# A change to a kernel

A Trainium2 kernel in raw Bass. Each change is traced through the code before it is run; then its result is given, and at the end why.

## The inputs

From the reference program:

~~~python
kernel_name = 'mk_seq_preln_d1_jaxref_r8_a25073'
_drawn_inputs = setup_inputs
def setup_inputs(seed: int=0):
    np.random.seed(seed)
    _w = jnp.asarray
    def _L0_attn_setup():
        import jax, jax.numpy as jnp
        import numpy as np
        N_HEADS = 16
        N_KV_HEADS = 4
        HEAD_DIM = 128
        D_MODEL = 256
        SINK = 4
        WINDOW = 32
        B, T = (2, 256)
        def _sink_window_mask(t: int) -> jnp.ndarray:
            pos = jnp.arange(t)
            q = pos[:, None]
            k = pos[None, :]
            return (k <= q) & ((k < SINK) | (k >= q - WINDOW + 1))
        def _masked_softmax(scores: jnp.ndarray, mask: jnp.ndarray) -> jnp.ndarray:
            floor = jnp.finfo(scores.dtype).min
            ms = jnp.where(mask, scores, floor)
            row_max = jnp.max(ms, axis=-1, keepdims=True)
            row_max = jnp.where(jnp.isfinite(row_max), row_max, jnp.zeros_like(row_max))
            ex = jnp.exp(ms - row_max) * mask.astype(scores.dtype)
            denom = jnp.maximum(jnp.sum(ex, axis=-1, keepdims=True), 1e-09)
            return ex / denom
        key = jax.random.key(seed)
        k0, k1, k2, k3, k4 = jax.random.split(key, 5)
        s = 1.0 / np.sqrt(D_MODEL)
        return {'x': jax.random.normal(k0, (B, T, D_MODEL), dtype=jnp.float32), 'wq': jax.random.normal(k1, (N_HEADS * HEAD_DIM, D_MODEL), dtype=jnp.float32) * s, 'wk': jax.random.normal(k2, (N_KV_HEADS * HEAD_DIM, D_MODEL), dtype=jnp.float32) * s, 'wv': jax.random.normal(k3, (N_KV_HEADS * HEAD_DIM, D_MODEL), dtype=jnp.float32) * s, 'wo': jax.random.normal(k4, (D_MODEL, N_HEADS * HEAD_DIM), dtype=jnp.float32) * s}
    _L0_attn_in = _L0_attn_setup()
    def _L0_ffn_setup():
        import jax, jax.numpy as jnp
        import numpy as np
        QMAX = 127.0
        QMIN = -128.0
        key = jax.random.key(seed)
        k1, k2, k3 = jax.random.split(key, 3)
        B, N, D, O = (4, 512, 256, 256)
        x = jax.random.normal(k1, (B, N, D), dtype=jnp.float32)
        weight = jax.random.normal(k2, (O, D), dtype=jnp.float32)
        bias = jax.random.normal(k3, (O,), dtype=jnp.float32)
        return {'x': x, 'weight': weight, 'bias': bias}
    _L0_ffn_in = _L0_ffn_setup()
    _d = {'L0_attn_x': _L0_attn_in['x'], 'L0_attn_wq': _L0_attn_in['wq'], 'L0_attn_wk': _L0_attn_in['wk'], 'L0_attn_wv': _L0_attn_in['wv'], 'L0_attn_wo': _L0_attn_in['wo'], 'L0_ffn_weight': _L0_ffn_in['weight'], 'L0_ffn_bias': _L0_ffn_in['bias']}
    _x0 = _d['L0_attn_x']
    _d['L0_attn_x'] = jax.random.normal(jax.random.fold_in(jax.random.key(seed), 1), (16, 256, 256), dtype=_x0.dtype)
    del _x0
    return _d
def setup_inputs(seed=0):
    import zlib
    import numpy as np
    out = dict(_drawn_inputs(seed))
    spreads = {}
    factors = {}
    for name, (base, spread) in spreads.items():
        noise = np.random.default_rng([zlib.crc32(name.encode()), seed]).standard_normal(out[name].shape)
        drawn = base * np.exp(spread * noise) if base else spread * noise
        out[name] = jnp.asarray(drawn.astype(out[name].dtype))
    for name, factor in factors.items():
        out[name] = (out[name] * factor).astype(out[name].dtype)
    return out
~~~

## The kernel

This version passes the check below. Parts that the changes do not touch are left out, as marked.

~~~python
from contextlib import ExitStack
import concourse.bass as bass
from concourse import mybir
F32 = mybir.dt.float32
F16 = mybir.dt.float16
BF16 = mybir.dt.bfloat16
I32 = mybir.dt.int32
ALU = mybir.AluOpType
ACT = mybir.ActivationFunctionType
AX = mybir.AxisListType
B, T, D = 16, 256, 256
H, KV, HD = 16, 4, 128
NT = 9
STEP, WIN, KEYS = 28, 32, 64
# ... lines 15 to 19 left out
BANK_Q = (0, 1)
BANK_S = (2, 3)
BANK_PT = 2
BANK_F = 3
# ... lines 24 to 36 left out
def build(nc, x_d, wq_d, wk_d, wv_d, wo_d, wf_d, bias_d, mask_d, idh_d, idb_d, idf_d, out_d):
    with ExitStack() as ctx:
        def sb(name, shape, dt):
            return ctx.enter_context(nc.sbuf_tensor(name, shape, dt))
        def sem(name):
            return ctx.enter_context(nc.semaphore(name))
        X = sb("X", [128, 2 * B, D], F32)
# ... lines 44 to 54 left out
        big = sb("big", [128, KV, 1024], F32)
        pool16 = sb("pool16", [128, 8192], F16)
        wo32 = pool16[:, :].bitcast(F32).rearrange("p (g n) -> p g n", g=KV)
        small = sb("small", [128, 2, 1024], F32)
        wf = sb("wf", [128, 2, D], F32)
        wfr = sb("wfr", [128, 2, D], F32)
        wfi = sb("wfi", [128, 2, D], BF16)
        ones = sb("ones", [128, 128], F32)
# ... lines 63 to 69 stand in the diff
        osc = sb("osc", [128, 1], F32)
        ft = sb("ft", [128, 8], F32)
        cst = sb("cst", [128, 4], F32)
        st = sb("st", [128, 2, 2, 6], F32)
        mv = sb("mv", [128, 2, 2, 2], F32)
        rs = sb("rs", [128, 2, 2, 2], F32)
        xn = sb("xn", [128, 2, D], F32)
        xhl = sb("xhl", [128, 2, 2, D], F16)
# ... lines 78 to 82 left out
        VW = [VW0[:, :, :, :],
# ... lines 84 to 89 left out
        E = sb("E", [128, 2, NT, KEYS], F32)
# ... lines 91 to 105 left out
        ps = ctx.enter_context(nc.psum_tensor("ps", [128, 8, 512], F32))
# ... lines 107 to 109 left out
        ld_x = [sem(f"ld_x{b}") for b in range(B)]
        ld_q = [sem(f"ld_q{g}") for g in range(KV)]
        ld_o = [sem(f"ld_o{g}") for g in range(KV)]
        ld_k, ld_v, ld_mask = sem("ld_k"), sem("ld_v"), sem("ld_mask")
        ld_idf, ld_idh, ld_idb = sem("ld_idf"), sem("ld_idh"), sem("ld_idb")
        ld_wf, ld_b = sem("ld_wf"), sem("ld_b")
        vd = [sem(f"vd{p}") for p in range(2)]
        vw = [[sem(f"vw{i}{p}") for p in range(2)] for i in range(2)]
        out = [sem("out0"), sem("out1")]
        wf_ps = sem("wf_ps")
        xt_ps, k_ps, v_ps, q_ps = sem("xt_ps"), sem("k_ps"), sem("v_ps"), sem("q_ps")
        s_ps, pt_ps, o_ps, out_ps = sem("s_ps"), sem("pt_ps"), sem("o_ps"), sem("out_ps")
        ft_ps, fm_ps = sem("ft_ps"), sem("fm_ps")
        ln_h = sem("ln_h")
        k_h, v_h, q_h, expd = sem("k_h"), sem("v_h"), sem("q_h"), sem("expd")
        p_h, o_h = sem("p_h"), sem("o_h")
        f_t, f_ya = sem("f_t"), sem("f_ya")
        cst_ok, ln_st, ln_xn, xt_ok = sem("cst_ok"), sem("ln_st"), sem("ln_xn"), sem("xt_ok")
        osc_ok, esc_ok = sem("osc_ok"), sem("esc_ok")
        k_l, v_l, q_l = sem("k_l"), sem("v_l"), sem("q_l")
        s_m, s_mx, p_r = sem("s_m"), sem("s_mx"), sem("p_r")
        pt_ok, o_l = sem("pt_ok"), sem("o_l")
        f_x2, f_st, f_xn, f_s, f_xr, f_xq = (sem("f_x2"), sem("f_st"), sem("f_xn"), sem("f_s"),
                                             sem("f_xr"), sem("f_xq"))
        f_y, f_z, wf_s, p_dve = sem("f_y"), sem("f_z"), sem("wf_s"), sem("p_dve")
        z_ok, ld_z = sem("z_ok"), sem("ld_z")
        ln_rs, ln_l, s_d, p_n, p_l = (sem("ln_rs"), sem("ln_l"), sem("s_d"),
                                            sem("p_n"), sem("p_l"))
# ... lines 138 to 144 stand in the diff
        w_am = {n: sem(f"w_am_{n}") for n in TILES}
        w_all = {n: sem(f"w_all_{n}") for n in SCALES}
# ... lines 147 to 153 stand in the diff
            if name[0] == "q":
                return big[:, int(name[1]), :].rearrange("p (k r) -> p k r", k=2)
            return small[:, "kv".index(name), :].rearrange("p (k r) -> p k r", k=2)
        def w_loaded(name):
            return {"k": ld_k, "v": ld_v}.get(name) or (ld_o if name[0] == "o" else ld_q)[int(name[1])]
        def w_views(name, j):
            if name[0] == "o":
                h0 = 4 * int(name[1])
                dst = [WoT[:, h0:h0 + 4, l, :] for l in range(2)]
                js = slice(0, 4) if j is None else slice(2 * j, 2 * j + 2)
                return w_tile(name)[:, js, :], dst[0][:, js, :], dst[1][:, js, :], 6
            wt, at = {"k": (WkT, 0), "v": (WvT, 0)}.get(name) or (WqT, 512 * int(name[1]))
            n0, n1 = (0, 512) if j is None else (256 * j, 256 * j + 256)
            return (w_tile(name)[:, :, n0:n1], wt[:, :, 0, at + n0:at + n1], wt[:, :, 1, at + n0:at + n1], SCALES[name])
        def all_sums(name):
            return banks[BANK_O[1]][:, SCALES[name]:SCALES[name] + 1]
# ... lines 170 to 173 left out
        wq_v = wq_d.rearrange("(k p) (g r) -> g p k r", p=128, g=KV)
        wo_v = wo_d.rearrange("(g h p) d -> g p h d", p=128, g=KV)
        b_v = bass.AP(bias_d.tensor, bias_d.offset, [[0, 128], [1, D]])
        def q_views(p, f):
            src = bass.AP(ps, 512 * BANK_Q[f], [[4096, 128], [256, 2], [STEP, NT], [1, 32]])
            dst = [bass.AP(Qs, ((p * 2 + l) * NT * 128) + 64 * f, [[4 * NT * 128, 128], [32, 2], [128, NT], [1, 32]])
                   for l in range(2)]
            return src, dst
        def k_bank(b, f):
            return BANK_F if (b, f) == (0, 0) else BANK_KV
        def k_views(b, f):
            src = bass.AP(ps, 512 * k_bank(b, f), [[4096, 128], [256, 2], [STEP, 8], [1, KEYS - 4]])
            snk = bass.AP(ps, 512 * k_bank(b, f), [[4096, 128], [256, 2], [0, 8], [1, 4]])
            return src, snk, [Kw[:, b % 2, 2 * f:2 * f + 2, l] for l in range(2)]
# ... lines 188 to 209 left out
        def _(sp):
            def load_x(b):
                sp.dma_start(X[:, 2 * b:2 * b + 2, :], x_v[b]).then_inc(ld_x[b], 16)
            def v_windows(b):
                p = b % 2
                if b > 1:
                    for i in range(2):
                        sp.wait_ge(vw[i][p], 64 * (b // 2))
                for t in range(2):
                    sp.wait_ge(v_l, 2 * b + t + 1)
                    sp.dma_start(kept[p, 128 * t:128 * t + 128], Vn[:, t, :, :]).then_inc(vd[p], 16)
                if b > 1:
                    sp.wait_ge(o_ps, 8 * (b - 1))
                elif b == 1:
                    for g in range(KV):
                        sp.wait_ge(w_l[f"q{g}"], 2)
                    sp.dma_start(VW[1][64:128, :, 1, :], VW[0][64:128, :, 1, :]).then_inc(ld_z, 16)
                sp.wait_ge(vd[p], 32 * (b // 2 + 1))
                at_b = kept.offset + p * T * 1024
                for i in range(2):
                    for ls, row in ((slice(0, 2), 0), (slice(0, 1), 64)):
                        n = 512 * ls.stop
                        sinks = bass.AP(kept.tensor, at_b, [[1024, 4], [0, 4], [1, n]])
                        keys = bass.AP(kept.tensor, at_b + 4 * i * STEP * 1024, [[1024, KEYS - 4], [STEP * 1024, 4], [1, n]])
                        to = VW[p][:, 4 * i:4 * i + 4, ls, :].rearrange("p w l n -> p w (l n)")
                        sp.dma_start(to[row:row + 4], sinks).then_inc(vw[i][p], 16)
                        sp.dma_start(to[row + 4:row + KEYS], keys).then_inc(vw[i][p], 16)
            def store(b):
                p = b % 2
                sp.wait_ge(f_o, 2 * b + 2)
# ... lines 240 to 255 stand in the diff
            sp.dma_start(wf[:, :, :], wf_d.rearrange("(t p) d -> p t d", p=128)).then_inc(ld_wf, 16)
            sp.dma_start(brow[:, :], b_v).then_inc(ld_b, 16)
            sp.dma_start(idf[:, :], idf_d).then_inc(ld_idf, 16)
            load_x(3)
            load_x(4)
            v_windows(1)
            load_x(5)
            for b in range(2, B):
# ... lines 264 to 269 left out
            sp.wait_ge(f_zp, 2)
            sp.dma_start(out_v[B - 2], yo[:, B % 2]).then_inc(out[B % 2], 16)
            sp.wait_ge(f_z, 1)
            sp.dma_start(out_v[B - 1][:, 0, :], yo[:, (B - 1) % 2, 0, :]).then_inc(out[(B - 1) % 2], 16)
            sp.wait_ge(out[0], 16 * (B // 2))
            sp.wait_ge(out[1], 16 * (B // 2 + 1))
        @block.tensor
        def _(pe):
            def scale_sums(name):
                tiles = [n for n in TILES if n[0] == "o"] if name == "o" else [name]
                if name == "k":
                    pe.wait_ge(cst_ok, 3)
                else:
                    pe.wait_ge(w_s[SUMS_ORDER[SUMS_ORDER.index(name) - 1]], 1)
                for i, n in enumerate(tiles):
                    pe.wait_ge(w_am[n], 1)
                    a = pe.matmul(all_sums(name), small_ones[:, :], am[:, AM[n]:AM[n] + 1],
                                  start=(i == 0), stop=(i == len(tiles) - 1))
                a.then_inc(w_all[name], 1)
# ... lines 289 to 298 left out
            def k_fill(b, f):
                if b == 0:
                    pe.wait_ge(w_l["k"], f + 1)
# ... lines 302 to 310 left out
            def v_fill(b, t):
                if b == 0:
                    pe.wait_ge(w_l["v"], 2)
                n = 0
                for k in range(2):
                    for xl, wl in PAIRS:
                        n += 1
                        a = pe.matmul(banks[v_bank(b, t)][:, :], xT[:, b % 2, k, xl, t * 128:t * 128 + 128], WvT[:, k, wl, :],
                                      start=(n == 1), stop=(n == 6))
                a.then_inc(v_ps, 1)
            def q_fill(u, f):
# ... lines 322 to 324 left out
                if b == 0:
                    pe.wait_ge(w_l[f"q{g}"], f + 1)
# ... lines 327 to 339 left out
            def scores(u):
# ... lines 341 to 345 left out
                for c, (s0, s1) in enumerate(CHUNKS):
                    if u == NU - 1:
                        pe.wait_ge(s_m, u)
                    elif c == 0 and u > 1:
# ... lines 350 to 361 left out
            def f_free(t):
# ... lines 363 to 365 left out
                elif t == 2:
                    pe.wait_ge(v_l, 4)
                elif t == 8:
                    pe.wait_ge(wf_s, 13)
                elif g == 3 and b + 2 < B:
                    pe.wait_ge(xt_ok, b + 3)
                elif at(9, t) is not None:
                    pe.wait_ge(f_t, at(9, t) + 1)
                elif at(10, t) is not None and t < NU - 2:
                    pe.wait_ge(f_y, 2 * at(10, t) + 2)
            def kv_fill(t):
# ... lines 377 to 380 left out
                elif t == 1:
# ... lines 382 to 384 left out
                elif t == 2:
                    pe.wait_ge(k_l, 3)
                    v_fill(1, 0)
                    pe.wait_ge(s_m, t + 1)
                    v_fill(1, 1)
                else:
# ... lines 391 to 394 left out
                    (v_fill if kind else k_fill)(b + 1, n)
            def p_transpose(u):
# ... lines 397 to 400 left out
                elif u == NU - 1:
# ... lines 402 to 408 left out
            def pv(u, j):
# ... lines 410 to 418 left out
                elif u > NU - 3:
                    pe.wait_ge(o_l, 2 * u + j - 3)
                elif u:
                    pe.wait_ge(o_l, 2 * u + j - 1)
                elif j == 1:
                    pe.wait_ge(w_s["o"], 1)
# ... lines 425 to 431 left out
            def out_proj(u):
# ... lines 433 to 435 left out
                if b == 0:
                    pe.wait_ge(w_l[f"o{g}"], 2)
# ... lines 438 to 471 left out
            def ffn_mm(b):
# ... lines 473 to 477 left out
                elif b == B - 3:
# ... lines 479 to 496 left out
            def ffn_weights():
                v = half(BANK_F, BF16)[:, 0:512].rearrange("p (k o) -> p k o", k=2)
                pe.wait_ge(wf_s, 12)
                pe.wait_ge(ld_idb, 16)
                pe.wait_ge(s_m, 9)
                for k in range(2):
                    for t in range(2):
                        a = pe.transpose(v[:, k, t * 128:t * 128 + 128], wfi[:, t, k * 128:k * 128 + 128], idb[:, :])
                a.then_inc(wf_ps, 1)
# ... lines 506 to 528 stand in the diff
                back, more = t > 1, b + 1 < B
                last, mm = at(9, t), at(10, t)
                scores(t)
                if back:
                    pv(t - 2, 0)
                    pv(t - 2, 1)
                q_fill(t + 1, 0)
# ... lines 536 to 542 stand in the diff
                    x_transpose(b + 2)
                if t == 8:
                    ffn_weights()
                if last is not None:
                    ffn_t(last)
                if mm is not None:
                    ffn_mm(mm)
# ... lines 550 to 555 stand in the diff
            q_fill(u + 1, 1)
            pv(u - 2, 0)
            pv(u - 2, 1)
            p_transpose(u - 1)
            scores(u + 1)
            out_proj(u - 3)
            pv(u - 1, 0)
            pv(u - 1, 1)
# ... lines 564 to 576 left out
            ffn_last(0)
            ffn_last(1)
        @block.scalar
        def _(act):
            def weight_squares(name):
                act.wait_ge(w_loaded(name), 16)
                src, hi, _, _ = w_views(name, None)
                act.activation(hi, src, ACT.Square, accum_out=am[:, AM[name]:AM[name] + 1]).then_inc(w_am[name], 1)
# ... lines 585 to 592 stand in the diff
                act.wait_ge(ln_xn, 2 * b + 2)
                if b:
                    act.wait_ge(xt_ps, b)
                act.activation(xhl[:, :, 0, :], xn[:, :, :], ACT.Copy).then_inc(ln_h, 1)
            def k_high(b, f):
                src, snk, dst = k_views(b, f)
                act.wait_ge(k_ps, 2 * b + f + 1)
                act.activation(dst[0][:, :, :, 4:KEYS], src, ACT.Copy)
# ... lines 601 to 606 left out
            def q_high(u, f):
                src, dst = q_views(u % 2, f)
                act.wait_ge(q_ps, 2 * u + f + 1)
                act.activation(dst[0], src, ACT.Copy).then_inc(q_h, 1)
            def exps(u):
# ... lines 612 to 615 left out
                act.activation(E[:, p], Sm[:, p], ACT.Exp, scale=esc[:, u % KV:u % KV + 1]).then_inc(expd, 1)
# ... lines 617 to 623 left out
            def ffn_t_evac(b):
# ... lines 625 to 627 left out
                src = bass.AP(ps, 512 * (BANK_PT if b == B - 2 else BANK_F), [[4096, 128], [1, 256]]).bitcast(BF16)
                act.activation(xqT[:, :, :], src.rearrange("p (k t) -> p k t", k=2), ACT.Copy).then_inc(f_t, 1)
# ... lines 630 to 634 left out
            def ffn_scaled(b):
                act.wait_ge(fm_ps, b + 1)
                act.wait_ge(f_o, 2 * b - 1)
                for t in range(2):
                    act.activation(y[:, t, :], fm_view(b, t), ACT.Copy, scale=fx[b % 2][:, 2 + t:3 + t]).then_inc(f_ya, 1)
# ... lines 640 to 647 left out
                act.activation(PP[:, p, :, 0, :], Pn[:, p], ACT.Copy).then_inc(p_h, 1)
            def o_high(u, j):
                src, cols = o_view(u, j)
                if j == 0 and u < 2:
                    act.wait_ge(w_l[f"o{u}"], 2)
                act.wait_ge(o_ps, 2 * u + j + 1)
                if j == 0 and u > 1:
                    act.wait_ge(out_ps, u - 1)
# ... lines 656 to 684 stand in the diff
                p_high(t - 1)
                if back:
                    o_high(t - 2, 0)
                    o_high(t - 2, 1)
                q_high(t + 1, 0)
# ... lines 690 to 695 stand in the diff
                    v_high(1, 0)
                    v_high(1, 1)
                elif more:
                    kind, n = KV_TILE[g]
                    (v_high if kind else k_high)(b + 1, n)
                if g == 3 and b + 2 < B:
# ... lines 702 to 707 stand in the diff
                if t == 2 or (g == 1 and t > 1 and b + 2 < B):
                    ln_split(b + 2)
                if 1 <= t <= 3:
                    weight_high(f"o{t}")
            u = NU - 2
            p_high(u - 1)
            q_high(u + 1, 0)
            q_high(u + 1, 1)
# ... lines 716 to 737 left out
        def _(dve):
            def ln_stats(b):
                p = b % 2
                dve.wait_ge(ld_x[b], 16)
                for t in range(2):
                    dve.bn_stats(st[:, p, t, :], X[:, 2 * b + t, :]).then_inc(ln_st, 1)
                    dve.wait_ge(ln_st, 4 * b + 2 * t + 1)
                    dve.bn_aggr(mv[:, p, t, :], st[:, p, t, :]).then_inc(ln_st, 1)
            def ln_norm(b):
# ... lines 747 to 750 left out
                for t in range(2):
                    dve.tensor_scalar(xn[:, t, :], X[:, 2 * b + t, :], mv[:, p, t, 0:1], rs[:, p, t, 0:1],
                                      ALU.subtract, ALU.mult).then_inc(ln_xn, 1)
            def k_low(b, f):
                src, snk, dst = k_views(b, f)
                dve.wait_ge(k_h, 2 * b + f + 1)
                dve.tensor_tensor(dst[1][:, :, :, 4:KEYS], src, dst[0][:, :, :, 4:KEYS], ALU.subtract)
                dve.tensor_tensor(dst[1][:, :, :, 0:4], snk, dst[0][:, :, :, 0:4], ALU.subtract).then_inc(k_l, 1)
            def v_low(b, t):
                dve.wait_ge(v_h, 2 * b + t + 1)
                dve.tensor_tensor(Vn[:, t, 1, :], banks[v_bank(b, t)][:, :], Vn[:, t, 0, :], ALU.subtract).then_inc(v_l, 1)
            def q_low(u, f):
# ... lines 763 to 775 stand in the diff
                p = u % 2
                dve.wait_ge(expd, u + 1)
                dve.tensor_reduce(sm[:, p, :], E[:, p], AX.X, ALU.add).then_inc(p_r, 1)
                dve.wait_ge(p_r, 3 * u + 1)
                dve.tensor_scalar(sg[:, p, :], sm[:, p, :], 1e-9, 1.0 / P_UP, ALU.max, ALU.mult).then_inc(p_r, 1)
                dve.wait_ge(p_r, 3 * u + 2)
                dve.reciprocal(rr[:, p, :], sg[:, p, :]).then_inc(p_r, 1)
            def o_low(u, j):
                src, cols = o_view(u, j)
                dve.wait_ge(o_h, 2 * u + j + 1)
                dve.scalar_tensor_tensor(OT[:, u % 2, 1, :, cols], src, 1.0 / P_UP, OT[:, u % 2, 0, :, cols],
                                         ALU.mult, ALU.subtract).then_inc(o_l, 1)
            def ffn_residual(b):
                x2 = X[:, 2 * b:2 * b + 2, :]
                dve.wait_ge(out_ps, KV * b + 4)
                if b == 0:
                    dve.wait_ge(osc_ok, 1)
                dve.scalar_tensor_tensor(x2, banks[BANK_OUT][:, :].rearrange("p (t d) -> p t d", t=2), osc[:, 0:1],
                                         x2, ALU.mult, ALU.add).then_inc(f_x2, 1)
            def ffn_stats(b):
                dve.wait_ge(f_x2, b + 1)
                for t in range(2):
                    dve.bn_stats(st2[:, t, :], X[:, 2 * b + t, :]).then_inc(f_st, 1)
                    dve.wait_ge(f_st, 4 * b + 2 * t + 1)
                    dve.bn_aggr(mv2[:, t, :], st2[:, t, :]).then_inc(f_st, 1)
            def ffn_norm(b):
                dve.wait_ge(f_rs, 2 * b + 2)
                for t in range(2):
                    dve.tensor_scalar(xn2[:, t, :], X[:, 2 * b + t, :], mv2[:, t, 0:1], rs2[:, t, 0:1],
                                      ALU.subtract, ALU.mult).then_inc(f_xn, 1)
                dve.wait_ge(f_xn, 2 * b + 2)
                dve.tensor_reduce(fx[b % 2][:, 0:2], xn2[:, :, :], AX.X, ALU.max, apply_absolute_value=True).then_inc(f_s, 1)
                dve.wait_ge(f_s, 3 * b + 1)
                dve.tensor_scalar(fx[b % 2][:, 2:4], fx[b % 2][:, 0:2], 1.0 / 127.0, 1e-12, ALU.mult, ALU.max).then_inc(f_s, 1)
                dve.wait_ge(f_s, 3 * b + 2)
                dve.reciprocal(fx[b % 2][:, 4:6], fx[b % 2][:, 2:4]).then_inc(f_s, 1)
            def ffn_quant(b):
                dve.wait_ge(f_s, 3 * b + 3)
                for t in range(2):
                    dve.tensor_scalar(xr[:, t, :], xn2[:, t, :], fx[b % 2][:, 4 + t:5 + t], MAGIC, ALU.mult, ALU.add).then_inc(f_xr, 1)
# ... lines 816 to 818 left out
                dve.tensor_scalar(xq[:, :, :], xr[:, :, :], MAGIC, 127.0, ALU.subtract, ALU.min).then_inc(f_xq, 1)
            def ffn_out(b):
# ... lines 821 to 823 left out
                for t in range(2):
                    dve.scalar_tensor_tensor(y[:, t, :], fm_view(b, t), fx[b % 2][:, 2 + t:3 + t],
                                             wsrow[:, :], ALU.mult, ALU.mult).then_inc(f_y, 1)
            def last_residual(t):
                x2 = X[:, 2 * (B - 1) + t, :]
                dve.wait_ge(out_ps, NU + t)
                dve.scalar_tensor_tensor(x2, out_view(B - 1, t), osc[:, 0:1], x2, ALU.mult, ALU.add).then_inc(f_x2, 1)
# ... lines 831 to 834 left out
            def last_quant(t):
                f, n = fx[(B - 1) % 2], 3 * (B - 1 + t)
                dve.wait_ge(f_rs, 2 * (B + t))
                dve.tensor_scalar(xn2[:, t, :], X[:, 2 * (B - 1) + t, :], mv2[:, t, 0:1], rs2[:, t, 0:1],
                                  ALU.subtract, ALU.mult).then_inc(f_xn, 1)
                dve.wait_ge(f_xn, 2 * (B - 1) + t + 1)
                dve.tensor_reduce(f[:, t:t + 1], xn2[:, t, :], AX.X, ALU.max, apply_absolute_value=True).then_inc(f_s, 1)
                dve.wait_ge(f_s, n + 1)
                dve.tensor_scalar(f[:, 2 + t:3 + t], f[:, t:t + 1], 1.0 / 127.0, 1e-12, ALU.mult, ALU.max).then_inc(f_s, 1)
# ... lines 844 to 846 left out
                dve.tensor_scalar(xr[:, t, :], xn2[:, t, :], f[:, 4 + t:5 + t], MAGIC, ALU.mult, ALU.add).then_inc(f_xr, 1)
                dve.wait_ge(f_xr, 2 * (B - 1) + t + 1)
                dve.wait_ge(ft_ps, B - 1)
                dve.tensor_scalar(xq[:, t, :], xr[:, t, :], MAGIC, 127.0, ALU.subtract, ALU.min).then_inc(f_xq, 1)
            def last_out(t):
                dve.wait_ge(fm_ps, B + t)
                dve.wait_ge(f_xq, B + t)
                dve.scalar_tensor_tensor(xr[:, t, :], fm_view(B - 1, t), fx[(B - 1) % 2][:, 2 + t:3 + t],
                                         wsrow[:, :], ALU.mult, ALU.mult).then_inc(f_y, 1)
# ... lines 856 to 879 stand in the diff
                dve.wait_ge(w_s[f"q{g}"], 2)
                dve.tensor_scalar(esc[:, g:g + 1], dn[:, g:g + 1], dn[:, 4:5], 1.0 / (HD ** 0.5), ALU.mult, ALU.mult).then_inc(esc_ok, 1)
            def weight_low(name, js=(0, 1)):
                whole = len(js) == 2
                src, hi, lo, c = w_views(name, None if whole else js[0])
                dve.wait_ge(w_h[name], js[-1] + 1)
                dve.scalar_tensor_tensor(lo, src, up[:, c:c + 1], hi, ALU.mult, ALU.subtract).then_inc(w_l[name], len(js))
            def x_evac(b):
                dve.wait_ge(xt_ps, b + 1)
                dve.tensor_copy(xT[:, b % 2].rearrange("p k l t -> p (k l t)"), half(BANK_F, F16)).then_inc(xt_ok, 1)
            def ffn_weight_scale():
                f = ft
                dve.wait_ge(ld_wf, 16)
                dve.tensor_reduce(f[:, 2:4], wf[:, :, :], AX.X, ALU.max, apply_absolute_value=True).then_inc(wf_s, 1)
# ... lines 894 to 896 left out
                dve.tensor_scalar(f[:, 4:6], f[:, 2:4], 1.0 / 127.0, None, ALU.mult).then_inc(wf_s, 1)
                dve.wait_ge(wf_s, 3)
                dve.scalar_tensor_tensor(f[:, 6:8], f[:, 4:6], -128.0, f[:, 2:4], ALU.mult, ALU.add).then_inc(wf_s, 1)
# ... lines 900 to 902 left out
                dve.scalar_tensor_tensor(f[:, 4:6], f[:, 6:8], 1.0 / 127.0, f[:, 4:6], ALU.mult, ALU.add).then_inc(wf_s, 1)
                dve.wait_ge(wf_s, 6)
                dve.reciprocal(f[:, 6:8], f[:, 4:6]).then_inc(wf_s, 1)
            def ffn_weight_round():
# ... lines 907 to 909 left out
                for t in range(2):
                    dve.tensor_scalar(diag[:, t, :], idf[:, :], f[:, 4 + t:5 + t], None, ALU.mult).then_inc(wf_s, 1)
                for t in range(2):
                    dve.tensor_scalar(wfr[:, t, :], wf[:, t, :], f[:, 6 + t:7 + t], MAGIC, ALU.mult, ALU.add).then_inc(wf_s, 1)
                dve.wait_ge(wf_s, 11)
                dve.tensor_scalar(wfi[:, :, :], wfr[:, :, :], MAGIC, 127.0, ALU.subtract, ALU.min).then_inc(wf_s, 1)
            def ffn_weights():
                dve.wait_ge(wf_ps, 1)
                dve.tensor_copy(WfT[:, :, :], half(BANK_F, BF16)[:, 0:512].rearrange("p (k o) -> p k o", k=2)).then_inc(wf_s, 1)
                dve.wait_ge(wf_ps, 2)
                dve.tensor_copy(wsrow[:, :], banks[0][:, 0:256]).then_inc(wf_s, 1)
            dve.memset(cst[:, 0:2], 1e-5).then_inc(cst_ok, 1)
            dve.memset(cst[:, 2:4], -0.5).then_inc(cst_ok, 1)
            dve.memset(small_ones[:, :], 2.0 ** -10).then_inc(cst_ok, 1)
            dve.memset(ones[:, :], 1.0).then_inc(cst_ok, 1)
            dve.memset(VW[0][64:128, :, 1, :].bitcast(F32), 0.0).then_inc(z_ok, 1)
# ... lines 926 to 965 stand in the diff
                    o_low(t - 2, 0)
                    o_low(t - 2, 1)
                q_low(t + 1, 0)
                probs(t)
                q_low(t + 1, 1)
# ... lines 971 to 980 stand in the diff
                    v_low(1, 0)
                    v_low(1, 1)
                elif more:
                    kind, n = KV_TILE[g]
                    (v_low if kind else k_low)(b + 1, n)
                if mm is not None:
                    ffn_out(mm)
                if t == 8:
# ... lines 989 to 993 left out
                if quant is not None:
                    ffn_quant(quant)
                if g == 0 and b + 2 < B:
                    ln_stats(b + 2)
                if t == 2 or (g == 1 and t > 1 and b + 2 < B):
                    ln_norm(b + 2)
                if t == 5:
                    ffn_weight_scale()
# ... lines 1002 to 1014 stand in the diff
            probs(u + 1)
            p = (u + 1) % 2
            dve.wait_ge(p_r, 3 * NU)
            dve.wait_ge(p_l, NU - 2)
            dve.tensor_tensor(Pn[:, p], E[:, p], rr[:, p, :].unsqueeze(2).to_broadcast([128, NT, KEYS]),
                              ALU.mult).then_inc(p_dve, 1)
            o_low(u - 1, 0)
            dve.wait_ge(p_h, NU)
            dve.tensor_tensor(PP[:, p, :, 1, :], Pn[:, p], PP[:, p, :, 0, :], ALU.subtract).then_inc(p_dve, 1)
# ... lines 1024 to 1039 left out
        def _(pool):
            def ln_rstd(b):
                p = b % 2
                pool.wait_ge(ln_st, 4 * b + 4)
                pool.tensor_tensor(rs[:, p, :, 1], mv[:, p, :, 1], cst[:, 0:2], ALU.add).then_inc(ln_rs, 1)
                pool.wait_ge(ln_rs, 2 * b + 1)
                pool.tensor_tensor(rs[:, p, :, 0], rs[:, p, :, 1], cst[:, 2:4], ALU.pow).then_inc(ln_rs, 1)
            def ln_low(b):
                pool.wait_ge(ln_h, b + 1)
                pool.tensor_tensor(xhl[:, :, 1, :], xn[:, :, :], xhl[:, :, 0, :], ALU.subtract).then_inc(ln_l, 1)
            def f_rstd(b):
                pool.wait_ge(f_st, 4 * b + 4)
# ... lines 1052 to 1067 stand in the diff
                pool.tensor_tensor(Sm[:, p], Sm[:, p], mx[:, p, :].unsqueeze(2).to_broadcast([128, NT, KEYS]),
                                   ALU.subtract).then_inc(s_d, 1)
            def p_norm(u):
                p = u % 2
                pool.wait_ge(p_r, 3 * u + 3)
                if u > 1:
                    pool.wait_ge(p_l, u - 1)
                else:
                    pool.wait_ge(w_l["kv"[u]], 2)
                pool.tensor_tensor(Pn[:, p], E[:, p], rr[:, p, :].unsqueeze(2).to_broadcast([128, NT, KEYS]),
                                   ALU.mult).then_inc(p_n, 1)
            def p_low(u):
                p = u % 2
                pool.wait_ge(p_h, u + 1)
                pool.tensor_tensor(PP[:, p, :, 1, :], Pn[:, p], PP[:, p, :, 0, :], ALU.subtract).then_inc(p_l, 1)
            def add_bias(b, to):
                pool.wait_ge(ld_b, 16)
                if b > 1:
                    pool.wait_ge(out[b % 2], 16 * (b // 2))
                return pool.tensor_tensor(yo[:, b % 2], to, brow[:, :].unsqueeze(1).to_broadcast([128, 2, D]), ALU.add)
            def ffn_store(b):
                pool.wait_ge(f_y, 2 * b + 2)
                add_bias(b, y[:, :, :]).then_inc(f_o, 1)
                pool.wait_ge(f_o, 2 * b + 1)
                pool.tensor_tensor(yo[:, b % 2], yo[:, b % 2], X[:, 2 * b:2 * b + 2, :], ALU.add).then_inc(f_o, 1)
# ... lines 1093 to 1120 stand in the diff
                    f_rstd(done)
                if g == 0 and b + 2 < B:
                    ln_rstd(b + 2)
            p_low(NU - 3)
            s_shift(NU - 2)
            p_norm(NU - 2)
            s_shift(NU - 1)
            p_low(NU - 2)
# ... lines 1129 to 1131 left out
            add_bias(B - 2, X[:, 2 * (B - 2):2 * (B - 1), :]).then_inc(f_xb, 1)
# ... lines 1133 to 1138 left out
            add_bias(B - 1, X[:, 2 * (B - 1):2 * B, :]).then_inc(f_xb, 1)
            pool.wait_ge(f_ya, 2)
            pool.tensor_tensor(y[:, :, :], y[:, :, :], wsrow[:, :].unsqueeze(1).to_broadcast([128, 2, D]), ALU.mult).then_inc(f_zp, 1)
# ... lines 1142 to 1144 left out
def constants(np):
    m = np.full((128, NT, KEYS), -1.0e38, np.float32)
    for s in range(NT):
        k0 = STEP * max(s - 1, 0)
        for i in range(32):
            q = STEP * s + i
            keys = list(range(4)) + list(range(k0, k0 + 60))
# ... lines 1152 to 1157 left out
def kernel(**inputs):
# ... lines 1159 to 1168 left out
    for name, a, dt in given:
        arrays[f"in_{name}"] = a
        args.append(nc.dram_tensor(f"in_{name}", a.shape, dt, kind="ExternalInput").ap())
# ... lines 1172 to 1175 left out
~~~

## The check

Each version is built for the chip and then run in the instruction-level simulator with its race detector on. The run must end, and the outputs must be finite and agree with the reference within bounds. A version can fail by a data race, a semaphore race, a deadlock, NaN or inf, wrong values, a read of memory that it has not written, or a refusal by the build. The simulator fills memory that was never written with NaN and refuses most reads of bytes that still belong to an earlier tile.

## Change 1, to the kernel above

~~~diff
--- before.py
+++ after.py
@@ -63,7 +63,6 @@
         small_ones = sb("small_ones", [128, 128], F32)
         diag = sb("diag", [128, 2, 128], F32)
         am = sb("am", [128, 10], F32)
-        amx = sb("amx", [128, 7], F32)
         up = sb("up", [128, 7], F32)
         dn = sb("dn", [128, 7], F32)
         esc = sb("esc", [128, KV], F32)
@@ -138,7 +137,6 @@
         f_rs, f_o, f_xb, f_zp = sem("f_rs"), sem("f_o"), sem("f_xb"), sem("f_zp")
         TILES = ["k", "v"] + [f"q{g}" for g in range(KV)] + [f"o{g}" for g in range(KV)]
         AM = {"q0": 0, "q1": 1, "q2": 2, "q3": 3, "k": 4, "v": 5, "o0": 6, "o1": 7, "o2": 8, "o3": 9}
-        MAXIMA = ("v", "q2", "q3")
         SCALES = {"q0": 0, "q1": 1, "q2": 2, "q3": 3, "k": 4, "v": 5, "o": 6}
         SUMS_ORDER = ("k", "q0", "v", "q1", "q2", "q3", "o")
         SCALE_OPS = 3
@@ -147,7 +145,7 @@
         w_s = {n: sem(f"w_s_{n}") for n in SCALES}
         w_h = {n: sem(f"w_h_{n}") for n in TILES}
         w_l = {n: sem(f"w_l_{n}") for n in TILES}
-        w_c = {n: sem(f"w_c_{n}") for n in ("v", "q2", "q3", "o1", "o2", "o3")}
+        w_c = {n: sem(f"w_c_{n}") for n in ("v", "o1", "o2", "o3")}
         def w_tile(name):
             if name[0] == "o":
                 return wo32[:, int(name[1]), :].rearrange("p (h d) -> p h d", h=4)
@@ -240,16 +238,16 @@
                 sp.dma_start(out_v[b], yo[:, p]).then_inc(out[p], 16)
             load_x(0)
             sp.dma_start(w_tile("k"), wk_v).then_inc(ld_k, 16)
+            sp.dma_start(w_tile("q0"), wq_v[0]).then_inc(ld_q[0], 16)
             sp.dma_start(idh[:, :], idh_d).then_inc(ld_idh, 16)
             sp.dma_start(w_tile("v"), wv_v).then_inc(ld_v, 16)
-            sp.dma_start(w_tile("q0"), wq_v[0]).then_inc(ld_q[0], 16)
             sp.dma_start(w_tile("q1"), wq_v[1]).then_inc(ld_q[1], 16)
             sp.dma_start(mask[:, :, :], mask_d).then_inc(ld_mask, 16)
             load_x(1)
             sp.dma_start(w_tile("q2"), wq_v[2]).then_inc(ld_q[2], 16)
+            sp.dma_start(w_tile("q3"), wq_v[3]).then_inc(ld_q[3], 16)
             for g in range(KV):
                 sp.dma_start(w_tile(f"o{g}"), wo_v[g]).then_inc(ld_o[g], 16)
-            sp.dma_start(w_tile("q3"), wq_v[3]).then_inc(ld_q[3], 16)
             load_x(2)
             v_windows(0)
             sp.dma_start(idb[:, :], idb_d).then_inc(ld_idb, 16)
@@ -506,23 +504,23 @@
                 pe.wait_ge(q_l, 2 * 9 + 1)
                 pe.matmul(banks[0][:, 0:256], ones[:, :], diag[:, :, :].rearrange("p t o -> p (t o)"),
                           start=True, stop=True).then_inc(wf_ps, 1)
+            scale_sums("k")
+            scale_sums("q0")
             pe.wait_ge(ld_idh, 16)
-            scale_sums("k")
             x_transpose(0)
-            scale_sums("q0")
-            scale_sums("v")
             pe.wait_ge(xt_ok, 1)
             k_fill(0, 0)
+            scale_sums("v")
             q_fill(0, 0)
             q_fill(0, 1)
-            v_fill(0, 0)
             scores(0)
             scale_sums("q1")
+            v_fill(0, 0)
             v_fill(0, 1)
+            scale_sums("q2")
             q_fill(1, 0)
             q_fill(1, 1)
             kv_fill(0)
-            scale_sums("q2")
             x_transpose(1)
             for t in range(1, NU - 2):
                 b, g = divmod(t, KV)
@@ -536,7 +534,6 @@
                 q_fill(t + 1, 1)
                 if t == 1:
                     scale_sums("q3")
-                    scale_sums("o")
                 if more:
                     kv_fill(t)
                 if g == 3 and b + 2 < B:
@@ -550,6 +547,8 @@
                 p_transpose(t - 1)
                 if back and t < NU - 3:
                     out_proj(t - 2)
+                if t == 1:
+                    scale_sums("o")
             u = NU - 2
             scores(u)
             q_fill(u + 1, 0)
@@ -585,8 +584,6 @@
             def weight_high(name, js=(0, 1)):
                 whole = len(js) == 2
                 act.wait_ge(w_s["o" if name[0] == "o" else name], SCALE_OPS)
-                if name in MAXIMA:
-                    act.wait_ge(w_loaded(name), 16)
                 src, hi, _, c = w_views(name, None if whole else js[0])
                 act.activation(hi, src, ACT.Copy, scale=up[:, c:c + 1]).then_inc(w_h[name], len(js))
             def ln_split(b):
@@ -656,29 +653,29 @@
                 act.activation(OT[:, u % 2, 0, :, cols], src, ACT.Copy, scale=1.0 / P_UP).then_inc(o_h, 1)
             weight_squares("k")
             ln_split(0)
+            weight_squares("q0")
             weight_high("k", (0,))
-            weight_squares("q0")
-            weight_high("k", (1,))
             weight_high("q0", (0,))
             weight_high("q0", (1,))
+            weight_squares("v")
             k_high(0, 0)
+            weight_high("v")
             q_high(0, 0)
             q_high(0, 1)
             weight_squares("q1")
+            weight_high("k", (1,))
+            weight_squares("q2")
+            weight_high("q1")
             v_high(0, 0)
-            weight_high("q1")
             exps(0)
             v_high(0, 1)
-            weight_squares("o0")
+            weight_high("q2")
             q_high(1, 0)
             q_high(1, 1)
             ln_split(1)
-            weight_squares("o1")
-            weight_high("q2")
+            weight_squares("q3")
             k_high(0, 1)
             x_evac(1)
-            weight_squares("o2")
-            weight_squares("o3")
             for t in range(1, NU - 2):
                 b, g = divmod(t, KV)
                 back, more, last = t > 1, b + 1 < B, at(9, t)
@@ -690,6 +687,7 @@
                 exps(t)
                 q_high(t + 1, 1)
                 if t == 1:
+                    weight_squares("o0")
                     weight_high("q3")
                     k_high(1, 0)
                 elif t == 2:
@@ -702,6 +700,10 @@
                     x_evac(b + 2)
                 if last is not None:
                     ffn_t_evac(last)
+                if t == 1:
+                    weight_squares("o1")
+                    weight_squares("o2")
+                    weight_squares("o3")
                 pt_evac(t - 1)
                 if t == 1:
                     weight_high("o0")
@@ -763,13 +765,15 @@
                 src, dst = q_views(u % 2, f)
                 dve.wait_ge(q_h, 2 * u + f + 1)
                 dve.tensor_tensor(dst[1], src, dst[0], ALU.subtract).then_inc(q_l, 1)
-            def s_max(u):
+            def s_mask(u):
                 p = u % 2
                 dve.wait_ge(s_ps, 2 * u + 2)
                 if u == 0:
                     dve.wait_ge(ld_mask, 16)
                 both = bass.AP(ps, 512 * BANK_S[0], [[4096, 128], [KEYS, NT], [1, KEYS]])
                 dve.tensor_tensor(Sm[:, p], both, mask[:, :, :], ALU.add).then_inc(s_m, 1)
+            def s_peak(u):
+                p = u % 2
                 dve.wait_ge(s_m, u + 1)
                 dve.tensor_reduce(mx[:, p, :], Sm[:, p], AX.X, ALU.max).then_inc(s_mx, 1)
             def probs(u):
@@ -856,24 +860,14 @@
                 dve.wait_ge(f_y, 2 * (B - 2) + t + 1)
                 dve.wait_ge(f_xb, 2)
                 dve.tensor_tensor(yo[:, (B - 1) % 2, t, :], yo[:, (B - 1) % 2, t, :], xr[:, t, :], ALU.add).then_inc(f_z, 1)
-            def weight_maximum(name):
-                dve.wait_ge(w_loaded(name), 16)
-                src = w_tile(name).rearrange("p k r -> p (k r)")
-                dve.tensor_reduce(am[:, AM[name]:AM[name] + 1], src, AX.X, ALU.max, apply_absolute_value=True).then_inc(w_am[name], 1)
             def scale(name):
                 c = SCALES[name]
-                d, total = dn[:, c:c + 1], all_sums(name)
+                d = dn[:, c:c + 1]
                 dve.wait_ge(w_all[name], 1)
-                if name in MAXIMA:
-                    dve.tensor_scalar(amx[:, c:c + 1], total, 1e-30, 1e30, ALU.max, ALU.min).then_inc(w_s[name], 1)
-                    dve.wait_ge(w_s[name], 1)
-                    dve.tensor_scalar(d.bitcast(I32), amx[:, c:c + 1].bitcast(I32), 0x7F800000, None,
-                                      ALU.bitwise_and).then_inc(w_s[name], 1)
-                else:
-                    dve.tensor_scalar(d.bitcast(I32), total.bitcast(I32), 1, 0x3F800000,
-                                      ALU.logical_shift_right, ALU.bitwise_and).then_inc(w_s[name], 1)
-                    dve.wait_ge(w_s[name], 1)
-                    dve.tensor_scalar(d, d, 2.0 ** 59, 2.0 ** -50, ALU.mult, ALU.max).then_inc(w_s[name], 1)
+                dve.tensor_scalar(d.bitcast(I32), all_sums(name).bitcast(I32), 1, 0x3F800000,
+                                  ALU.logical_shift_right, ALU.bitwise_and).then_inc(w_s[name], 1)
+                dve.wait_ge(w_s[name], 1)
+                dve.tensor_scalar(d, d, 2.0 ** 59, 2.0 ** -50, ALU.mult, ALU.max).then_inc(w_s[name], 1)
                 dve.wait_ge(w_s[name], 2)
                 dve.reciprocal(up[:, c:c + 1], d).then_inc(w_s[name], 1)
             def exp_scale(g):
@@ -926,40 +920,39 @@
             ln_stats(0)
             ln_norm(0)
             scale("k")
-            weight_maximum("v")
+            scale("q0")
             weight_low("k", (0,))
             x_evac(0)
-            scale("q0")
-            scale("v")
             weight_low("q0", (0,))
             weight_low("q0", (1,))
+            scale("v")
             exp_scale(0)
             k_low(0, 0)
             q_low(0, 0)
             q_low(0, 1)
+            ln_stats(1)
+            s_mask(0)
+            scale("q1")
+            s_peak(0)
+            exp_scale(1)
             weight_low("k", (1,))
-            s_max(0)
-            scale("q1")
+            weight_low("q1")
             v_low(0, 0)
-            weight_low("q1")
-            exp_scale(1)
             v_low(0, 1)
-            ln_stats(1)
             probs(0)
+            scale("q2")
+            exp_scale(2)
             ln_norm(1)
-            weight_maximum("q2")
+            weight_low("q2")
             q_low(1, 0)
             q_low(1, 1)
-            scale("q2")
-            exp_scale(2)
-            weight_maximum("q3")
             k_low(0, 1)
-            ln_stats(2)
             for t in range(1, NU - 2):
                 b, g = divmod(t, KV)
                 back, more = t > 1, b + 1 < B
                 done, norm, quant, mm = (at(n, t) for n in (6, 7, 8, 10))
-                s_max(t)
+                s_mask(t)
+                s_peak(t)
                 if done is not None:
                     ffn_residual(done)
                 if back:
@@ -971,10 +964,7 @@
                 if t == 1:
                     scale("q3")
                     exp_scale(3)
-                    scale("o")
-                    dve.wait_ge(w_s["v"], 2)
-                    dve.wait_ge(w_s["o"], 2)
-                    dve.tensor_tensor(osc[:, :], dn[:, 5:6], dn[:, 6:7], ALU.mult).then_inc(osc_ok, 1)
+                    weight_low("q3")
                 if t == 1:
                     k_low(1, 0)
                 elif t == 2:
@@ -1002,13 +992,20 @@
                 if t == 6:
                     ffn_weight_round()
                 if t == 1:
+                    ln_stats(2)
+                    scale("o")
+                    dve.wait_ge(w_s["v"], 2)
+                    dve.wait_ge(w_s["o"], 2)
+                    dve.tensor_tensor(osc[:, :], dn[:, 5:6], dn[:, 6:7], ALU.mult).then_inc(osc_ok, 1)
                     weight_low("o0")
             u = NU - 2
-            s_max(u)
+            s_mask(u)
+            s_peak(u)
             q_low(u + 1, 0)
             q_low(u + 1, 1)
             probs(u)
-            s_max(u + 1)
+            s_mask(u + 1)
+            s_peak(u + 1)
             o_low(u - 2, 0)
             o_low(u - 2, 1)
             ffn_residual(B - 2)
@@ -1052,16 +1049,18 @@
                 pool.tensor_tensor(rs2[:, :, 1], mv2[:, :, 1], cst[:, 0:2], ALU.add).then_inc(f_rs, 1)
                 pool.wait_ge(f_rs, 2 * b + 1)
                 pool.tensor_tensor(rs2[:, :, 0], rs2[:, :, 1], cst[:, 2:4], ALU.pow).then_inc(f_rs, 1)
-            def weight_high(name):
-                src, hi, _, c = w_views(name, None)
-                pool.wait_ge(w_s[name], SCALE_OPS)
-                pool.tensor_scalar(hi, src, up[:, c:c + 1], None, ALU.mult).then_inc(w_h[name], 2)
             def weight_low(name, js=(0, 1)):
                 src, hi, lo, c = w_views(name, None if len(js) == 2 else js[0])
+                if name == "v":
+                    to = E[:, :, :, :].rearrange("p u s k -> p (u s k)")[:, 0:1024].rearrange("p (k r) -> p k r", k=2)
+                    pool.wait_ge(w_s[name], SCALE_OPS)
+                else:
+                    to = src
+                    pool.wait_ge(w_h[name], js[-1] + 1)
+                pool.tensor_tensor(to, src, up[:, c:c + 1].unsqueeze(2).to_broadcast(list(src.shape)), ALU.mult).then_inc(w_c[name], len(js))
                 pool.wait_ge(w_h[name], js[-1] + 1)
-                pool.tensor_scalar(src, src, up[:, c:c + 1], None, ALU.mult).then_inc(w_c[name], len(js))
                 pool.wait_ge(w_c[name], js[-1] + 1)
-                pool.tensor_tensor(lo, src, hi, ALU.subtract).then_inc(w_l[name], len(js))
+                pool.tensor_tensor(lo, to, hi, ALU.subtract).then_inc(w_l[name], len(js))
             def s_shift(u):
                 p = u % 2
                 pool.wait_ge(s_mx, u + 1)
@@ -1093,28 +1092,25 @@
             pool.wait_ge(cst_ok, 3)
             ln_rstd(0)
             ln_low(0)
-            weight_high("v")
             weight_low("v")
+            ln_rstd(1)
             s_shift(0)
-            ln_rstd(1)
             p_norm(0)
             ln_low(1)
-            weight_low("q2")
-            ln_rstd(2)
             for t in range(1, NU - 2):
                 b, g = divmod(t, KV)
                 done, kept = at(6, t), at(11, t)
                 p_low(t - 1)
                 s_shift(t)
-                if t == 1:
-                    weight_low("q3")
-                elif t <= 4:
+                if 2 <= t <= 4:
                     weight_low(f"o{t - 1}", (0,))
                 if kept is not None:
                     ffn_store(kept)
                 if t == 3 or (g == 2 and t > 2 and b + 2 < B):
                     ln_low(b + 2)
                 p_norm(t)
+                if t == 1:
+                    ln_rstd(2)
                 if 2 <= t <= 4:
                     weight_low(f"o{t - 1}", (1,))
                 if done is not None:
~~~

### Trace

1. The hunks in order.
- `amx`, `MAXIMA` and two `w_c` keys go. `w_c` keeps v, o1, o2, o3.
- SP: the q0 load moves before `idh`, and the q3 load before the o loads.
- PE: the order of `scale_sums`, `v_fill(0,0)` and `x_transpose(0)` changes. Sums "o" move to the end of t=1.
- ACT: v, q2 and q3 get `weight_squares`. The o squares move into t=1. `weight_high("k",(1,))` and `weight_high("v")` move.
- DVE: `s_max` splits into `s_mask` and `s_peak`. `weight_maximum` goes, and `scale` has one form. q2 and q3 lows come here, and `ln_stats(2)` moves to the end of t=1.
- Pool: `weight_high` goes. `weight_low` uses a broadcast multiply, with E as scratch for v. The q2 and q3 lows leave, and `ln_rstd(2)` moves after `p_norm(1)`.

2. Removed names. Printed uses of `amx`, `MAXIMA`, `weight_maximum` and `s_max` are all deleted. Pool `weight_low` is now called with v, o1, o2, o3 only, which are exactly the `w_c` keys. Closed for the printed lines.

3. Operands of the new pool multiply. `up[:, c:c+1].unsqueeze(2)` is [128,1,1], broadcast to [128,2,512] for v and [128,2,256] for an o half. The E view takes 1024 of 2·9·64 = 1152 fp32 per partition, so it stays in bounds and becomes [128,2,512], matching src and hi. All operands are SBUF, which the Trainium skill requires for GpSimd.

4. Is E still in use as scratch when `exps(0)` writes E[:,0]? Pool writes E after `w_s["v"]` reaches 3, waits `w_c["v"]` >= 2, then subtracts and adds 2 to `w_l["v"]`. PE `v_fill(0,0)` waits `w_l["v"]` >= 2 and raises `v_ps`. ACT runs `v_high(0,0)`, which needs that V bank, before `exps(0)`. DVE `v_low(0,0)` waits `v_h` and precedes `probs(0)`. The body of `v_high` is left out, but `s_shift(0)` also follows the subtraction on pool, and each Q7 core handles the same partitions throughout. `exps(1)` is later still. The first reader of E is the subtraction, over exactly the 1024 written floats. No NaN arises.

5. Does pool race ACT on v? Pool's first operation only reads the v tile and `up`, while ACT `weight_high("v")` reads the same tile and writes WvT hi. `lo = to - hi` waits `w_h["v"]` >= 2. The tile's load is covered: ACT waits `ld_v` in the squares, then `w_am`, PE, `w_all`, DVE and `w_s` follow. `p_norm(1)` waits `w_l["v"]` >= 2 before Pn[:,1], after every read of the tile.

6. The o lows on pool. `to = src`, and `w_h` is awaited before the in-place multiply. ACT adds 2 for the whole tile, so its read is finished. `w_c` goes 1 then 2, matching `js[-1] + 1`. Pool-to-pool dependence has its semaphore wait.

7. Sums bank `BANK_O[1]`. PE order is k, q0, v, q1, q2, q3, o, equal to `SUMS_ORDER`; each waits `w_s[prev] >= 1`. In the single `scale` form the first DVE operation reads `all_sums` and makes `w_s` 1, so the later operations touch only SBUF. PE never writes the bank during a DVE read. Sums "o" come at the end of t=1; `pv(0,1)` at t=2 waits `w_s["o"]` >= 1. The bank-collision suspicion closes there.

8. Values. For v the squares give 128·1024/256 = 512 in total, times 2^-10 = about 0.5. At exactly 0.5 the shift and mask give 2^-64, times 2^59 is 2^-5, so `up` = 32. Slightly below 0.5 gives 2^-6 and 64. Weights of rms 1/16 become 2 or 4, safe in fp16. `osc` and `exp_scale` use `dn`, final at `w_s` = 2, which is what both wait for. The squares written into hi are scratch, overwritten by `weight_high` after `w_s` = 3.

9. Startup cycle check. ACT: squares k, `ln_split(0)`, squares q0, high k0. DVE: `ln_norm(0)`, scale k, scale q0, low k0, `x_evac(0)`. PE: sums k, sums q0, transpose, `k_fill`. `ln_norm(0)` precedes scale q0 on DVE, so ACT reaches squares q0. PE sums v needs squares v, placed before `k_high(0,0)`. ACT high v needs scale v, which DVE reaches after low q0, itself fed by ACT. `k_low(0,0)` needs `k_high(0,0)`, issued before high v. No cycle.

10. Second stretch. `scores(0)` needs q0 and the first half of K only; `s_mask(0)` follows. PE sums q1 comes after scores and its squares q1 on ACT wait for nothing later. DVE scale q1 releases ACT high q1, then DVE low q1. Pool: low v, `ln_rstd(1)` waiting `ln_st` >= 8, then `s_shift(0)`. DVE runs `ln_stats(1)` before `s_mask(0)`, so that 8 arrives. ACT then does `v_high(0,0)`, `exps(0)`, `v_high(0,1)`. DVE does both `v_low`, then `probs(0)`. Scale q2 follows, its sums issued after `v_fill(0,1)`. ACT high q2 waits on it, and nothing DVE needed before it lies behind high q2. `ln_norm(1)` precedes low q2, and ACT needs it only at `ln_split(1)`.

11. t=1. PE: q_fill(2) needs `w_l["q2"]` = 2, given before the loop. Sums q3 needs squares q3, also before the loop. DVE scale q3, ACT high q3, DVE low q3, `k_low(1,0)`, `ln_stats(2)`, scale o. ACT squares o1 to o3 precede `pt_evac(0)`, and PE sums o follows `p_transpose(0)`, whose `p_low(0)` is first in pool's t=1. Pool `ln_rstd(2)` waits `ln_st` >= 12 after `p_norm(1)`; nothing on DVE before `ln_stats(2)` needs a later pool item. ACT high o0 follows scale o. At t=2 `ln_norm(2)` can get `ln_rs` = 6. Middle trips such as t=4 keep `ln_stats(3)` and `ln_rstd(3)`; the tail runs the same mask and peak pair.

12. Overlaid buffers. `s_mask(0)` now precedes `weight_low("k",(1,))`. Does Sm share the k tile? Sm's declaration is left out. `p_norm(0)` waits `w_l["k"]` >= 2, which guards the only overlay of that tile the printed lines indicate, through Pn. VW[1]'s first copy waits all four `w_l` of q at 2; after those, no weight reader of q2 or q3 remains, since ACT high precedes DVE low. `o_high(0,0)` waits `w_l["o0"]` >= 2.

13. V and K banks. `v_fill(0,0)` and `(0,1)` keep their relative order and have no bank wait of their own. `kv_fill(0)` still follows both, with its waits left out. DVE still performs both `v_low` before `k_low(0,1)`. No printed line conflicts.

14. Weighing. The riskiest access is pool's scratch use of E; `pe.wait_ge(w_l["v"], 2)` and the pool order before `s_shift(0)` close it. Bank sharing, counts and queue orders hold. The residue is unprinted overlays and hidden waits. The forecast is a pass.

Verdict before the run: it passes the check (chance of passing: 85 in 100).

### Result

The version passed the check. It also gave the right result on a Trainium2 chip.

## Why change 1 passed

A near version deadlocked:

~~~text
DeadlockException: Deadlock detected!
simulate(): machine quiescent with 8 timeline(s) still parked — deadlock:
  Core 0: DVE waits for PL, PL waits for ACT, ACT waits for DVE.
  Core 0: DVE is stuck at I-10424 (EventSemaphore, just before kernel.py:754): ln_rs (Sem186) is 4 and must be >= 6. PL I-12397 (TensorTensor, kernel.py:1041) would add 1, but comes 21 instructions after I-12361, where PL is stuck; 25 more instructions would add to it.
  Core 0: PL is stuck at I-12361 (TensorTensor, kernel.py:1081): p_h (Sem156) is 2 and must be >= 3. ACT I-8982 (Activation, kernel.py:645) would add 1, but comes 5 instructions after I-8976, where ACT is stuck; 61 more instructions would add to it.
[cut]
~~~

From that version to this one:

~~~diff
--- before.py
+++ after.py
@@ -1110,4 +1110,6 @@
                     ln_low(b + 2)
                 p_norm(t)
+                if t == 1:
+                    ln_rstd(2)
                 if 2 <= t <= 4:
                     weight_low(f"o{t - 1}", (1,))
~~~

The easiest break is the pool's `ln_rstd(2)`. The change removes it from before the loop and moves DVE's `ln_stats(2)` to the end of trip 1. The added `if t == 1:` / `ln_rstd(2)`, after `p_norm(t)`, keeps the pair complete. It waits for `ln_st` >= 12, which `ln_stats(2)` supplies. Its two increments take `ln_rs` from 4 to 6 before trip 2's `ln_norm(2)`.

Without those lines, the next such call is `ln_rstd(3)` at t = 4. The message shows this: DVE is stuck with `ln_rs` at 4, needing 6, and pool's I-12397, which would add 1, stands 21 instructions beyond I-12361. Pool is stuck there in trip 3's `p_low(2)`, with `p_h` at 2 and 3 needed. That increment comes from ACT's `p_high(2)`, also in trip 3. ACT waits for DVE at I-8976, likely in trip 2's `ln_split(2)`, whose wait is `ln_xn` >= 6; the message does not name that wait.

The deciding rule comes from the code and the message: an in-order queue cannot reach a later increment while an earlier wait on it depends on that increment. The other new risk, E as scratch for v, is closed by `w_l["v"]` before `v_fill(0,0)` and by pool running `weight_low("v")` before `s_shift(0)`.

The trace in hindsight. The forecast was right. Step 11 decided it: it placed `ln_rstd(2)` after `p_norm(1)`, took `ln_st` to 12 and found `ln_rs` = 6 for `ln_norm(2)`, exactly the count that the near version lacked.

Step 7 is false in a detail: "each waits `w_s[prev] >= 1`". The first, k, has no predecessor and waits for `cst_ok` >= 3; the other six wait as stated.

Steps 4, 10, 12 and 13 rested partly on left-out bodies, waits or overlays (`v_high`, `scores`, Sm and Pn, `kv_fill`). The pass settles these doubts for the simulated run, and the chip run separately gave the right result.

To carry over. When a producer is moved out of a prologue into an unrolled loop on in-order queues, recount its semaphore for the first consuming trip, and check that every increment needed stands before any wait that depends on that consumer.
